# A change to a kernel

A Trainium2 kernel in Tile for eight cores. Each change is traced through the code before it is run; then its result is given, and at the end why.

## The inputs

From the reference program:

~~~python
kernel_name = 'mk_sandwich_d1_jaxref_r4_d56d23'
~~~

The reference program's inputs, by name, type and shape, before any split over the cores:

~~~text
L0_attn_x: bfloat16 [4, 1024, 512]
L0_attn_Wq: bfloat16 [512, 512]
L0_attn_Wk: bfloat16 [512, 128]
L0_attn_Wv: bfloat16 [512, 128]
L0_attn_Wo: bfloat16 [512, 512]
L0_ffn_gate_w: bfloat16 [64, 512]
L0_ffn_gate_up_proj: bfloat16 [64, 512, 384]
L0_ffn_down_proj: bfloat16 [64, 192, 512]
L0_ffn_shared_gate_w: bfloat16 [384, 512]
L0_ffn_shared_up_w: bfloat16 [384, 512]
L0_ffn_shared_down_w: bfloat16 [512, 384]
~~~

## The kernel

This version passes the check below.

~~~python
import numpy as np
import concourse.bass as bass
import concourse.tile as tile
from concourse import mybir
from concourse.kernels.custom_comms.mesh import tile_mesh_allgather_device, tile_mesh_alltoall_device
G = [list(range(8))]
W8 = ("core_a", "core_b", "hbm")
BF = mybir.dt.bfloat16
F32 = mybir.dt.float32
I32 = mybir.dt.int32
U32 = mybir.dt.uint32
ALU = mybir.AluOpType
ACTF = mybir.ActivationFunctionType
AX = mybir.AxisListType
NB, S, D, E, CAP, I_, SI = 4, 1024, 512, 64, 128, 192, 384
T = NB * S
EPS = 1e-5
def input_shard_spec():
    return {
        "L0_attn_x": (None, W8, None),
        "L0_attn_Wq": (None, W8),
        "L0_attn_Wk": (None, W8),
        "L0_attn_Wv": (None, W8),
        "L0_ffn_gate_up_proj": (W8, None, None),
        "L0_ffn_down_proj": (W8, None, None),
    }
def _tables():
    import ml_dtypes
    bf = ml_dtypes.bfloat16
    inv = 1.0 / 10000.0 ** (np.arange(8, dtype=np.float32) / 8)
    fr = np.outer(np.arange(S, dtype=np.float32), inv)
    c, s = np.cos(fr), np.sin(fr)
    rope = np.zeros((128, S), np.float32)
    for h in range(4):
        for d in range(16):
            rope[32 * h + d] = c[:, d // 2]
            rope[32 * h + 16 + d] = (-1.0 if d % 2 == 0 else 1.0) * s[:, d // 2]
    ident = np.eye(128, dtype=np.float32)
    tri = (np.arange(128)[:, None] <= np.arange(128)[None, :]).astype(np.float32)
    rep = np.zeros((128, 128), np.float32)
    for r in range(32):
        for cc in range(128):
            rep[r, cc] = 1.0 if r % 16 == cc % 16 else 0.0
    selb = np.zeros((128, 8, 128), np.float32)
    for e in range(8):
        for a in range(16):
            for b in range(8):
                selb[e * 16 + a, b, 8 * a + b] = 1.0
    diag = np.zeros((128, 8, 8), np.float32)
    for e in range(8):
        diag[e * 16:(e + 1) * 16, e, :] = 1.0
    iota16 = np.tile(np.arange(16, dtype=np.float32)[None], (128, 1))
    big = np.concatenate([ident, tri, rep, selb.reshape(128, -1), diag.reshape(128, -1), iota16], 1).astype(bf)
    small = np.zeros((128, 40), np.float32)
    small[:, 0] = np.arange(128)
    small[:, 1] = T + 128 + np.arange(128)
    small[:, 8:40] = (np.arange(32) + 1)[None]
    return rope.astype(bf), big, small
def kernel(tc: tile.TileContext, ins: dict, outs: list) -> None:
    nc = tc.nc
    x, wq, wk, wv = (ins["L0_attn_" + k] for k in ("x", "Wq", "Wk", "Wv"))
    wo = ins["L0_attn_Wo"]
    gw, gup, dwn = ins["L0_ffn_gate_w"], ins["L0_ffn_gate_up_proj"], ins["L0_ffn_down_proj"]
    sg, su, sd = ins["L0_ffn_shared_gate_w"], ins["L0_ffn_shared_up_w"], ins["L0_ffn_shared_down_w"]
    out = outs[0][:, :, :].rearrange("b (r p) d -> b p r d", p=128)
    rope_np, big_np, small_np = _tables()
    rope_d = nc.inline_tensor(rope_np, name="rope_tab")
    big_d = nc.inline_tensor(big_np, name="big_tab")
    small_d = nc.inline_tensor(small_np, name="small_tab")
    with (
        tc.sbuf_pool(name="const", bufs=1) as cp,
        tc.sbuf_pool(name="work", bufs=2) as wp,
        tc.sbuf_pool(name="ptile", bufs=5) as pp,
        tc.psum_pool(name="psS", bufs=2) as psS,
        tc.psum_pool(name="psA", bufs=1) as psA,
        tc.psum_pool(name="psM", bufs=3) as psM,
        tc.tile_pool(name="dram", bufs=1, space=bass.MemoryType.DRAM) as dp,
    ):
        xs = cp.tile([128, NB, D], BF, name="xs")
        xv = x[:, :, :].rearrange("b p d -> p b d")
        nc.sync.dma_start(out=xs[:, 0, :], in_=xv[:, 0, :])
        NCB = big_np.shape[1]
        big = cp.tile([128, NCB], BF, name="big")
        nc.scalar.dma_start(out=big[:, 0:384], in_=big_d[:, 0:384])
        wqs = cp.tile([128, 4, 64], BF, name="wqs")
        nc.scalar.dma_start(out=wqs[:], in_=wq[:, :].rearrange("(k p) c -> p k c", p=128))
        for b in range(1, NB):
            nc.sync.dma_start(out=xs[:, b, :], in_=xv[:, b, :])
        ident, tri, rep = big[:, 0:128], big[:, 128:256], big[0:32, 256:384]
        selb = big[:, 384:384 + 1024].rearrange("p (b s) -> p b s", b=8)
        diag = big[:, 1408:1408 + 64]
        iota16 = big[:, 1472:1488]
        wks = cp.tile([128, 4, 16], BF, name="wks")
        nc.scalar.dma_start(out=wks[:], in_=wk[:, :].rearrange("(k p) c -> p k c", p=128))
        wb = cp.tile([128, 4, 48], BF, name="wb")
        nc.scalar.dma_start(out=wb[:, :, 32:48], in_=wv[:, :].rearrange("(k p) c -> p k c", p=128))
        rope = cp.tile([128, S], BF, name="rope")
        nc.scalar.dma_start(out=rope[:], in_=rope_d[:, :])
        ropk = cp.tile([48, S], BF, name="ropk")
        nc.scalar.dma_start(out=ropk[0:32, :], in_=rope_d[0:32, :])
        mhalf = cp.tile([128, 4], F32, name="mhalf")
        nc.gpsimd.memset(mhalf[:], -0.5)
        nc.vector.memset(ropk[32:48, :], 1.0)
        wa = cp.tile([128, 4, 4, 32], BF, name="wa")
        wqv = wqs[:].rearrange("p k (h d) -> p (k h) d", h=4)
        wav = wa[:].rearrange("p k h d -> p (k h) d")
        nc.gpsimd.tensor_copy(wav[:, :, 0:16], wqv)
        nc.gpsimd.tensor_copy(wav[:, :, 16:32:2], wqv[:, :, 1:16:2])
        nc.gpsimd.tensor_copy(wav[:, :, 17:32:2], wqv[:, :, 0:16:2])
        nc.gpsimd.tensor_copy(wb[:, :, 0:16], wks[:])
        nc.gpsimd.tensor_copy(wb[:, :, 16:32:2], wks[:, :, 1:16:2])
        nc.gpsimd.tensor_copy(wb[:, :, 17:32:2], wks[:, :, 0:16:2])
        xtab = dp.tile([T + 128, D], BF, name="xtab")
        ptabs = [dp.tile([T + 128, D], BF, name="ptab0"), dp.tile([T + 128, D], BF, name="ptab1")]
        def misc(shape, dt):
            return psM.tile(shape, dt, name="m", tag="m")
        def rstd(var, n, name):
            r = wp.tile([128, n], F32, name=name)
            ve = wp.tile([128, n], F32, name=name + "e")
            nc.vector.tensor_scalar(ve[:], var, EPS, None, ALU.add)
            nc.gpsimd.tensor_tensor(r[:], ve[:], mhalf[:, 0:n], ALU.pow)
            return r
        def lnstats(src, name):
            st = wp.tile([128, 6], F32, name=name + "s")
            nc.vector.bn_stats(st[:], src)
            mv = wp.tile([128, 2], F32, name=name + "mv")
            nc.vector.bn_aggr(mv[:], st[:])
            return mv, rstd(mv[:, 1:2], 1, name + "r")
        def transpose4(src, name, bufs=2):
            ps = misc([128, 4, 128], BF)
            for k in range(4):
                nc.tensor.transpose(ps[:, k, :], src[:, 128 * k:128 * k + 128], ident)
            o = wp.tile([128, 4, 128], BF, name=name, bufs=bufs)
            nc.vector.tensor_copy(o[:], ps[:])
            return o
        state = [dict() for _ in range(NB)]
        mv0 = cp.tile([128, NB, 2], F32, name="mv0")
        r0 = cp.tile([128, NB], F32, name="r0")
        ve0 = cp.tile([128, NB], F32, name="ve0")
        xTs = []
        for grp in ((0,), (1, 2, 3)):
            lo, hi = grp[0], grp[-1] + 1
            for b in grp:
                st6 = wp.tile([128, 6], F32, name="st6")
                nc.vector.bn_stats(st6[:], xs[:, b, :])
                nc.vector.bn_aggr(mv0[:, b, :], st6[:])
            nc.vector.tensor_scalar(ve0[:, lo:hi], mv0[:, lo:hi, 1], EPS, None, ALU.add)
            nc.gpsimd.tensor_tensor(r0[:, lo:hi], ve0[:, lo:hi], mhalf[:, lo:hi], ALU.pow)
            for b in grp:
                xn = wp.tile([128, D], BF, name="xn")
                nc.vector.tensor_scalar(xn[:], xs[:, b, :], mv0[:, b, 0:1], r0[:, b:b + 1], ALU.subtract, ALU.mult)
                xTs.append(transpose4(xn, "xT", bufs=4))
        for b in range(NB):
            xall = wp.tile([128, 8, 512], BF, name="xall", tag="b8", bufs=4)
            tile_mesh_allgather_device(tc, xall[:], xTs[b][:].rearrange("p k t -> p (k t)"),
                                       "R p f -> S p R f", replica_groups=G)
            state[b]["xall"] = xall
        xl = state[3]["xall"]
        small = cp.tile([128, 40], F32, name="small")
        wos = cp.tile([128, 4, D], BF, name="wos")
        gws = cp.tile([64, D], BF, name="gws")
        sgs = [pp.tile([128, D], BF, name=f"sg{c}", tag="xg", bufs=10) for c in range(3)]
        sus = [pp.tile([128, D], BF, name=f"su{c}", tag="xg", bufs=10) for c in range(3)]
        sds = [pp.tile([128, SI], BF, name=f"sd{c}", tag="xg", bufs=10) for c in range(4)]
        gus = cp.tile([128, 8, 4, SI], BF, name="gus")
        dns = cp.tile([96, 8, 2, D], BF, name="dns")
        zer = cp.tile([128, 1, D], BF, name="zer")
        ones = cp.tile([128, 128], BF, name="ones")
        nc.gpsimd.memset(ones[:], 1.0)
        nc.gpsimd.memset(zer[:], 0.0)
        vps = []
        for b in range(NB):
            vp = cp.tile([128, 8, 32], BF, name=f"vp{b}")
            nc.vector.memset(vp[:], 0.0)
            nc.vector.memset(vp[:, :, 16:17], 1.0)
            vps.append(vp)
        rounds = [(0, 3), (3, 1)]
        sentinel = dp.tile([128, 2], BF, name="sentinel")
        hold = nc.sync.dma_start(out=sentinel[:, :], in_=xl[:, 7, 0:2])
        with tc.issue_after(hold.ins):
            nc.sync.dma_start(out=big[:, 384:NCB], in_=big_d[:, 384:NCB])
            nc.sync.dma_start(out=small[:], in_=small_d[:, :])
            nc.sync.dma_start(out=gws[:], in_=gw[:, :])
            for k in range(4):
                nc.sync.dma_start(out=wos[:, k], in_=wo[128 * k:128 * k + 128, :])
            for c in range(3):
                nc.sync.dma_start(out=sgs[c][:], in_=sg[128 * c:128 * c + 128, :])
                nc.sync.dma_start(out=sus[c][:], in_=su[128 * c:128 * c + 128, :])
            for c in range(4):
                nc.sync.dma_start(out=sds[c][:], in_=sd[128 * c:128 * c + 128, :])
            for e in range(8):
                for k in range(4):
                    nc.sync.dma_start(out=gus[:, e, k], in_=gup[e, 128 * k:128 * k + 128, :])
                for k in range(2):
                    nc.sync.dma_start(out=dns[:, e, k], in_=dwn[e, 96 * k:96 * k + 96, :])
            nc.sync.dma_start(out=xtab[T:T + 128, :], in_=zer[:, 0, :])
            for r, (b0, nb) in enumerate(rounds):
                for i in range(4 * b0, 4 * (b0 + nb)):
                    nc.sync.dma_start(
                        out=ptabs[r][256 * i:256 * (i + 1), :].rearrange("(k p) d -> p k d", p=128),
                        in_=zer[:].to_broadcast([128, 2, D]))
                nc.sync.dma_start(out=ptabs[r][T:T + 128, :], in_=zer[:, 0, :])
        sgT = cp.tile([128, 4, SI], BF, name="sgT")
        suT = cp.tile([128, 4, SI], BF, name="suT")
        sdT = cp.tile([128, 3, D], BF, name="sdT")
        gwT = cp.tile([128, 4, E], BF, name="gwT")
        def wT_gate():
            ps = misc([128, 4, 64], BF)
            for k in range(4):
                nc.tensor.transpose(ps[:, k, :], gws[:, 128 * k:128 * k + 128], ident[0:64, 0:64])
            nc.vector.tensor_copy(gwT[:], ps[:])
        def wT_up(src, dst, k):
            ps = misc([128, 3, 128], BF)
            for c in range(3):
                nc.tensor.transpose(ps[:, c, :], src[c][:, 128 * k:128 * k + 128], ident)
            nc.vector.tensor_copy(dst[:, k, :], ps[:].rearrange("p c t -> p (c t)"))
        def wT_down(k):
            ps = misc([128, 4, 128], BF)
            for c in range(4):
                nc.tensor.transpose(ps[:, c, :], sds[c][:, 128 * k:128 * k + 128], ident)
            nc.vector.tensor_copy(sdT[:, k, :], ps[:].rearrange("p c t -> p (c t)"))
        def qkv_units(b):
            st = state[b]
            st["qp"] = wp.tile([128, S], BF, name="qp")
            st["kb"] = wp.tile([48, S], BF, name="kb")
            st["kp"] = wp.tile([128, S], BF, name="kp")
            def kv(n):
                xa = st["xall"][:].rearrange("p r (k t) -> p k r t", k=4)
                sl = slice(512 * n, 512 * n + 512)
                pb = misc([48, 512], F32)
                for k in range(4):
                    nc.tensor.matmul(pb[:].rearrange("p (r t) -> p r t", r=4), wb[:, k, :],
                                     xa[:, k, 4 * n:4 * n + 4, :], start=(k == 0), stop=(k == 3))
                nc.vector.tensor_tensor(st["kb"][:, sl], pb[:], ropk[:, sl], ALU.mult)
            def q(n):
                xa = st["xall"][:].rearrange("p r (k t) -> p k r t", k=4)
                sl = slice(512 * n, 512 * n + 512)
                ps = misc([128, 512], F32)
                for k in range(4):
                    nc.tensor.matmul(ps[:].rearrange("p (r t) -> p r t", r=4), wa[:, k].rearrange("p h d -> p (h d)"),
                                     xa[:, k, 4 * n:4 * n + 4, :], start=(k == 0), stop=(k == 3))
                nc.vector.tensor_tensor(st["qp"][:, sl], ps[:], rope[:, sl], ALU.mult)
            def krep(n):
                sl = slice(512 * n, 512 * n + 512)
                pk = misc([128, 512], F32)
                nc.tensor.matmul(pk[:], rep, st["kb"][0:32, sl], start=True, stop=True)
                nc.vector.tensor_copy(st["kp"][:, sl], pk[:])
            def vrow(n):
                pv = misc([128, 4, 16], F32)
                for j in range(4):
                    jj = 4 * n + j
                    nc.tensor.matmul(pv[:, j, :], st["kb"][32:48, 128 * jj:128 * jj + 128], ident[32:48, 32:48],
                                     start=True, stop=True)
                nc.vector.tensor_copy(vps[b][:, 4 * n:4 * n + 4, 0:16], pv[:])
            return [lambda: kv(0), lambda: q(0), lambda: (krep(0), vrow(0)),
                    lambda: kv(1), lambda: q(1), lambda: (krep(1), vrow(1))]
        steps = []
        for b in range(NB):
            for J in range(2):
                js = [4 * J + i for i in range(4)] + list(range(4 * J))
                for n, j in enumerate(js):
                    steps.append((b, J, j, n == 0, n == len(js) - 1))
        accs = {}
        def s_exp(b, J, j, first, last):
            st = state[b]
            qp, kp = st["qp"], st["kp"]
            qo = 128 * max(0, j - 4 * J)
            pts = []
            for hp in range(2):
                sp = psS.tile([128, 2, 512], F32, name="sp", tag="sp")
                for hh in range(2):
                    h = 2 * hp + hh
                    hs = slice(32 * h, 32 * h + 32)
                    nc.tensor.matmul(sp[:, hh, qo:512], kp[hs, 128 * j:128 * j + 128],
                                     qp[hs, 512 * J + qo:512 * J + 512], start=True, stop=True)
                pt = pp.tile([128, 2, 512], BF, name="pt", bufs=5)
                nc.scalar.activation(pt[:, :, qo:512], sp[:, :, qo:512], ACTF.Exp, scale=0.25)
                if j >= 4 * J:
                    nc.vector.tensor_tensor(pt[:, :, qo:qo + 128], pt[:, :, qo:qo + 128],
                                            tri.unsqueeze(1).to_broadcast([128, 2, 128]), ALU.mult)
                pts.append(pt)
            return pts, qo
        def pv_step(b, J, j, first, last, pts, qo):
            if first:
                accs[(b, J)] = psA.tile([128, 512], F32, name="acc", tag="acc")
            acc = accs[(b, J)]
            for h in range(4):
                nc.tensor.matmul(acc[32 * h:32 * h + 32, qo:512], vps[b][:, j, :], pts[h // 2][:, h % 2, qo:512],
                                 start=first, stop=last, skip_group_check=True)
            if not last:
                return
            if "on" not in state[b]:
                state[b]["on"] = wp.tile([128, 8, 4, 16], BF, name="on")
            on = state[b]["on"]
            asb = wp.tile([128, 512], BF, name="asb")
            nc.vector.tensor_copy(asb[:], acc[:])
            ps = misc([128, 4, 4, 32], F32)
            for i in range(4):
                nc.tensor.matmul(ps[:, i].rearrange("p h d -> p (h d)"), asb[:, 128 * i:128 * i + 128], ident,
                                 start=True, stop=True)
            rc = wp.tile([128, 4, 4, 1], F32, name="rc")
            nc.vector.reciprocal(rc[:], ps[:, :, :, 16:17])
            nc.vector.tensor_tensor(on[:, 4 * J:4 * J + 4], ps[:, :, :, 0:16],
                                    rc[:].to_broadcast([128, 4, 4, 16]), ALU.mult)
            if J == 1:
                of = wp.tile([128, 8, 64], BF, name="of")
                tile_mesh_alltoall_device(tc, of[:], on[:].rearrange("p i h d -> p i (h d)"), replica_groups=G)
                state[b]["of"] = of
        mws = cp.tile([128, NB, 8, 16], BF, name="mws")
        def post_units(b):
            st = state[b]
            def u1():
                st["oT"] = transpose4(st["of"][:].rearrange("p r f -> p (r f)"), "oT")
            def u2():
                ps = misc([128, 512], F32)
                for k in range(4):
                    nc.tensor.matmul(ps[:], st["oT"][:, k, :], wos[:, k, :], start=(k == 0), stop=(k == 3))
                st["mv"], st["r"] = lnstats(ps[:], "lna")
                st["y"] = ps
            def u3():
                z = cp.tile([128, D], F32, name=f"z{b}")
                nc.vector.scalar_tensor_tensor(z[:], st["y"][:], st["r"][:], xs[:, b, :], ALU.mult, ALU.add)
                st["z"] = z
                st["mv2"], st["r2"] = lnstats(z[:], "lnb")
                mr = cp.tile([128, 1], F32, name=f"mr{b}")
                nc.gpsimd.tensor_tensor(mr[:], st["mv"][:, 0:1], st["r"][:], ALU.mult)
                st["mr"] = mr
            def u4():
                xn2 = wp.tile([128, D], BF, name="xn2")
                nc.vector.tensor_scalar(xn2[:], st["z"][:], st["mv2"][:, 0:1], st["r2"][:], ALU.subtract, ALU.mult)
                st["x2T"] = transpose4(xn2, "x2T")
                tile_mesh_allgather_device(
                    tc, xtab[S * b:S * b + S, :].rearrange("(r p) f -> p r f", p=128), xn2[:],
                    "R p f -> S p R f", replica_groups=G)
            def u5():
                pg = misc([128, E], F32)
                for k in range(4):
                    nc.tensor.matmul(pg[:], st["x2T"][:, k, :], gwT[:, k, :], start=(k == 0), stop=(k == 3))
                lg = wp.tile([128, E + 2], F32, name="lg")
                nc.vector.memset(lg[:, E:E + 2], -3.0e38)
                nc.vector.tensor_copy(lg[:, 0:E], pg[:])
                m8 = wp.tile([128, 8], F32, name="m8")
                nc.vector.max(m8[:], lg[:, 0:E])
                nm = wp.tile([128, 1], F32, name="nm")
                nc.vector.tensor_scalar(nm[:], m8[:, 0:1], -1.0, None, ALU.mult)
                nc.vector.memset(m8[:, 6:8], -3.0e38)
                lr = wp.tile([128, E + 2], F32, name="lr")
                nc.vector.match_replace(lr[:], m8[:], lg[:], 3.0e38)
                mw = wp.tile([128, 8, 16], BF, name="mw")
                lrv = lr[:, 0:E].rearrange("p (r e) -> p r e", r=8)
                nc.vector.tensor_scalar(mw[:, :, 0:8], lrv, 1.0e38, None, ALU.is_ge)
                ex = wp.tile([128, E], F32, name="ex")
                es = wp.tile([128, 1], F32, name="es")
                nc.scalar.activation(ex[:], lg[:, 0:E], ACTF.Exp, bias=nm[:], accum_out=es[:])
                st["mw"], st["ex"], st["es"] = mw, ex, es
            def u6():
                mw = st["mw"]
                rs = wp.tile([128, 1], F32, name="rs")
                nc.vector.reciprocal(rs[:], st["es"][:])
                nc.vector.scalar_tensor_tensor(mw[:, :, 8:16], st["ex"][:].rearrange("p (r e) -> p r e", r=8), rs[:],
                                               mw[:, :, 0:8], ALU.mult, ALU.mult)
                tile_mesh_alltoall_device(tc, mws[:, b], mw[:], replica_groups=G)
            return [u1, u2, u3, u4, u5, u6]
        def shared_units(b):
            st = state[b]
            def s1():
                st["pgt"] = misc([128, 3, 128], F32)
                for c in range(3):
                    for k in range(4):
                        nc.tensor.matmul(st["pgt"][:, c, :], sgT[:, k, 128 * c:128 * c + 128], st["x2T"][:, k, :],
                                         start=(k == 0), stop=(k == 3))
                th = wp.tile([128, 3, 128], F32, name="th", bufs=1)
                nc.scalar.activation(th[:], st["pgt"][:], ACTF.Tanh, scale=0.5)
                st["th"] = th
            def s2():
                put = misc([128, 3, 128], F32)
                for c in range(3):
                    for k in range(4):
                        nc.tensor.matmul(put[:, c, :], suT[:, k, 128 * c:128 * c + 128], st["x2T"][:, k, :],
                                         start=(k == 0), stop=(k == 3))
                tg = wp.tile([128, 3, 128], F32, name="tg", bufs=1)
                nc.vector.scalar_tensor_tensor(tg[:], st["th"][:], 1.0, st["pgt"][:], ALU.add, ALU.mult)
                hs = cp.tile([128, 3, 128], BF, name=f"hs{b}")
                nc.vector.scalar_tensor_tensor(hs[:], tg[:], 0.5, put[:], ALU.mult, ALU.mult)
                st["hs"] = hs
            return [s1, s2]
        msum = [None]
        def route_units(b, tail):
            st = state[b]
            M = mws[:, b]
            big_eng = nc.vector if tail else nc.gpsimd
            def r1():
                C = misc([128, 8, 8], F32)
                nc.tensor.matmul(C[:], tri, M[:, :, 0:8], start=True, stop=False, skip_group_check=True)
                if b:
                    nc.tensor.matmul(C[:], ones[:], msum[0][:].unsqueeze(1).to_broadcast([128, 8, 8]),
                                     start=False, stop=False, skip_group_check=True)
                for t in range(7):
                    n = 7 - t
                    nc.tensor.matmul(C[:, t + 1:8, :], ones[:], M[:, t:t + 1, 0:8].to_broadcast([128, n, 8]),
                                     start=False, stop=(t == 6), skip_group_check=True)
                pos = wp.tile([128, 8, 8], I32, name="pos")
                nc.vector.tensor_tensor(pos[:], C[:], M[:, :, 0:8], ALU.mult)
                nc.vector.tensor_scalar(pos[:], pos[:], 1, None, ALU.subtract)
                hl_i = wp.tile([128, 2, 64], I32, name="hli")
                pf = pos[:].rearrange("p t e -> p (t e)")
                nc.vector.tensor_scalar(hl_i[:, 0], pf, 3, None, ALU.arith_shift_right)
                nc.vector.tensor_scalar(hl_i[:, 1], pf, 7, None, ALU.bitwise_and)
                hl = wp.tile([128, 2, 64], BF, name="hl")
                nc.vector.tensor_copy(hl[:], hl_i[:])
                st["hl"] = hl
                if b + 1 < NB:
                    with nc.allow_low_precision("counts up to 32 are exact in bf16"):
                        ms = wp.tile([128, 8], BF, name="ms")
                        nc.vector.tensor_reduce(ms[:], M[:, :, 0:8].rearrange("p t e -> p e t"), AX.X, ALU.add)
                        if b:
                            nc.vector.tensor_tensor(ms[:], ms[:], msum[0][:], ALU.add)
                    msum[0] = ms
            def r2():
                hl = st["hl"]
                HI = wp.tile([128, 64, 16], BF, name="HI", bufs=3)
                nc.vector.tensor_tensor(HI[:], hl[:, 0].unsqueeze(2).to_broadcast([128, 64, 16]),
                                      iota16.unsqueeze(1).to_broadcast([128, 64, 16]), ALU.is_equal)
                LO = wp.tile([128, 64, 8], BF, name="LO")
                nc.vector.tensor_tensor(LO[:], hl[:, 1].unsqueeze(2).to_broadcast([128, 64, 8]),
                                      iota16[:, 0:8].unsqueeze(1).to_broadcast([128, 64, 8]), ALU.is_equal)
                LV = wp.tile([128, 8, 3, 8, 8], BF, name="LV", bufs=3)
                LOt = LO[:].rearrange("p (t e) b -> p t (e b)", t=8)
                big_eng.tensor_tensor(LV[:, :, 0].rearrange("p t e b -> p t (e b)"), LOt,
                                      small[:, 8 + 8 * b:16 + 8 * b].unsqueeze(2).to_broadcast([128, 8, 64]), ALU.mult)
                nc.vector.tensor_scalar(LV[:, :, 1].rearrange("p t e b -> p t (e b)"), LOt, small[:, 0:1], None, ALU.mult)
                big_eng.tensor_tensor(LV[:, :, 2], LO[:].rearrange("p (t e) b -> p t e b", t=8),
                                      M[:, :, 8:16].unsqueeze(3).to_broadcast([128, 8, 8, 8]), ALU.mult)
                st["HI"], st["LV"] = HI, LV
            return [r1, r2]
        def slots(b0, nb):
            Gp = misc([128, 3, 64], F32)
            n = 0
            for b in range(b0, b0 + nb):
                HIt = state[b]["HI"][:].rearrange("p (t e) a -> p t (e a)", t=8)
                LV = state[b]["LV"]
                for t in range(8):
                    nc.tensor.matmul(Gp[:], HIt[:, t, :], LV[:, t].rearrange("p v e b -> p v (e b)"),
                                     start=(n == 0), stop=(n == 8 * nb - 1))
                    n += 1
            gm = wp.tile([128, 3, 64], BF, name="gm")
            nc.vector.tensor_tensor(gm[:], Gp[:], diag.unsqueeze(1).to_broadcast([128, 3, 64]), ALU.mult)
            R = misc([128, 3, 8], F32)
            gmv = gm[:].rearrange("p v (e b) -> p b v e", b=8)
            for bb in range(8):
                nc.tensor.matmul(R[:], selb[:, bb, :], gmv[:, bb], start=(bb == 0), stop=(bb == 7))
            rs = wp.tile([128, 3, 8], F32, name="rsb")
            nc.vector.tensor_copy(rs[:], R[:])
            inv = wp.tile([128, 8], F32, name="inv")
            nc.vector.tensor_scalar(inv[:], rs[:, 0], 0.5, small[:, 1:2], ALU.is_lt, ALU.mult)
            ia = wp.tile([128, 8], F32, name="ia")
            nc.vector.scalar_tensor_tensor(ia[:], rs[:, 0], 128.0, rs[:, 1], ALU.mult, ALU.add)
            idx = wp.tile([128, 8], U32, name="idx")
            nc.vector.scalar_tensor_tensor(idx[:], ia[:], -128.0, inv[:], ALU.add, ALU.add)
            wsl = wp.tile([128, 8], F32, name="wsl")
            nc.vector.tensor_scalar(wsl[:], rs[:, 2], 0.5, None, ALU.mult)
            xgs = []
            for e in range(8):
                xg = pp.tile([128, D], BF, name="xg", tag="xg", bufs=10)
                nc.gpsimd.indirect_dma_start(xg[:], None, xtab[:, :], bass.IndirectOffsetOnAxis(ap=idx[:, e:e + 1], axis=0))
                xgs.append(xg)
            return idx, wsl, xgs
        def expert(r, e, sl, tail):
            idx, wsl, xgs = sl
            xgT = transpose4(xgs[e], "xgT")
            if tail:
                sp = psS.tile([128, 2, 512], F32, name="spx", tag="sp")
                ps = sp[0:96, 0, :].rearrange("p (c t) -> p c t", c=4)
                po = sp[:, 1, :]
            else:
                pst = misc([96, 4, 128], F32)
                ps = pst[:]
            for c in range(4):
                for k in range(4):
                    nc.tensor.matmul(ps[:, c, :], gus[:, e, k, 96 * c:96 * c + 96], xgT[:, k, :],
                                     start=(k == 0), stop=(k == 3))
            th = wp.tile([96, 2, 128], F32, name="eth")
            nc.scalar.activation(th[:], ps[:, 0:2, :], ACTF.Tanh, scale=0.5)
            tg = wp.tile([96, 2, 128], F32, name="etg")
            nc.vector.scalar_tensor_tensor(tg[:], th[:], 1.0, ps[:, 0:2, :], ALU.add, ALU.mult)
            hd = wp.tile([96, 2, 128], BF, name="ehd")
            nc.vector.tensor_tensor(hd[:], tg[:], ps[:, 2:4, :], ALU.mult)
            if not tail:
                pot = misc([128, 512], F32)
                po = pot[:]
            for c in range(2):
                nc.tensor.matmul(po, hd[:, c, :], dns[:, e, c, :], start=(c == 0), stop=(c == 1))
            eo = pp.tile([128, D], BF, name="eo", bufs=3)
            if tail:
                nc.scalar.activation(eo[:], po, ACTF.Copy, scale=wsl[:, e:e + 1])
            else:
                nc.vector.tensor_scalar(eo[:], po, wsl[:, e:e + 1], None, ALU.mult)
            nc.gpsimd.indirect_dma_start(ptabs[r][:, :], bass.IndirectOffsetOnAxis(ap=idx[:, e:e + 1], axis=0),
                                         eo[:], None, compute_op=ALU.add)
        def final(r, b):
            st = state[b]
            pr = wp.tile([128, 8, D], BF, name="pr", tag="b8", bufs=4)
            tile_mesh_alltoall_device(tc, pr[:], ptabs[r][S * b:S * b + S, :].rearrange("(r p) f -> p r f", p=128),
                                      replica_groups=G)
            ps = misc([128, 512], F32)
            for k in range(3):
                nc.tensor.matmul(ps[:], st["hs"][:, k, :], sdT[:, k, :], start=(k == 0), stop=False)
            for q in range(8):
                nc.tensor.matmul(ps[:], ident, pr[:, q, :], start=False, stop=(q == 7))
            mv, rr = lnstats(ps[:], "lnf")
            y = wp.tile([128, D], F32, name="y")
            nc.vector.scalar_tensor_tensor(y[:], ps[:], rr[:], st["z"][:], ALU.mult, ALU.add)
            cc = wp.tile([128, 1], F32, name="cc")
            nc.vector.scalar_tensor_tensor(cc[:], mv[:, 0:1], rr[:], st["mr"][:], ALU.mult, ALU.add)
            yo = wp.tile([128, D], BF, name="yo")
            nc.vector.tensor_scalar(yo[:], y[:], cc[:], None, ALU.subtract)
            ya = wp.tile([128, 8, D], BF, name="ya", tag="b8", bufs=4)
            tile_mesh_allgather_device(tc, ya[:], yo[:], "R p f -> S p R f", replica_groups=G)
            nc.sync.dma_start(out=out[b], in_=ya[:])
        fill = {}
        def put(g, fns):
            fill.setdefault(g, []).extend(fns)
        wunits = [wT_gate] + [lambda s_=s_, d_=d_, k=k: wT_up(s_, d_, k) for s_, d_ in ((sgs, sgT), (sus, suT)) for k in range(4)]
        wunits += [lambda k=k: wT_down(k) for k in range(3)]
        for n, u in enumerate(qkv_units(1)):
            put(4 + n, [u])
        for n, u in enumerate(wunits):
            put(12 + n // 2, [u])
        for b in (1, 2, 3):
            for n, u in enumerate(post_units(b - 1)):
                put(12 * b + 3 + n, [u])
            for n, u in enumerate(shared_units(b - 1)):
                put(12 * b + 9 + n, [u])
            if b < 3:
                for k, u in zip((1, 2, 5, 7, 10, 11), qkv_units(b + 1)):
                    put(12 * b + k, [u])
                for n, u in enumerate(route_units(b - 1, False)):
                    put(12 * b + 12 + n, [u])
        r2u = route_units(2, False)
        eng = {mybir.EngineType.PE, mybir.EngineType.Activation, mybir.EngineType.DVE, mybir.EngineType.Pool}
        with tc.manual_schedule(engines=eng):
            for u in qkv_units(0):
                u()
            prev = None
            for i, stp in enumerate(steps):
                cur = (stp, s_exp(*stp))
                if prev is not None:
                    pv_step(*prev[0], *prev[1])
                for f in fill.get(i, []):
                    f()
                prev = cur
            pv_step(*prev[0], *prev[1])
        for u in post_units(3):
            u()
        r3u = route_units(3, True)
        for u in r2u:
            u()
        sl1 = slots(0, 3)
        for u in r3u:
            u()
        sl2 = slots(3, 1)
        for e in range(8):
            expert(0, e, sl1, False)
        for u in shared_units(3):
            u()
        for e in range(8):
            expert(1, e, sl2, True)
        for b in range(3):
            final(0, b)
        final(1, 3)
~~~

## The check

Each version is built for the chip and then run in the instruction-level simulator with its race detector on. The run must end, and the outputs must be finite and agree with the reference within bounds. A version can fail by a data race, a semaphore race, a deadlock, NaN or inf, wrong values, a read of memory that it has not written, or a refusal by the build. The simulator fills memory that was never written with NaN and refuses most reads of bytes that still belong to an earlier tile. Tile gives a tile its slot at its first write; tiles of one tag take their slots in the order in which the code first writes them, while other ready work may be reordered; a deadlock over slots is found when the kernel is built.

## Change 1, to the kernel above

~~~diff
--- before.py
+++ after.py
@@ -252,8 +252,8 @@
                     nc.tensor.matmul(pv[:, j, :], st["kb"][32:48, 128 * jj:128 * jj + 128], ident[32:48, 32:48],
                                      start=True, stop=True)
                 nc.vector.tensor_copy(vps[b][:, 4 * n:4 * n + 4, 0:16], pv[:])
-            return [lambda: kv(0), lambda: q(0), lambda: (krep(0), vrow(0)),
-                    lambda: kv(1), lambda: q(1), lambda: (krep(1), vrow(1))]
+            return [(0, .85, .6, lambda: kv(0)), (0, .85, .6, lambda: q(0)), (1, .45, .73, lambda: (krep(0), vrow(0))),
+                    (0, .85, .6, lambda: kv(1)), (0, .85, .6, lambda: q(1)), (1, .45, .73, lambda: (krep(1), vrow(1)))]
         steps = []
         for b in range(NB):
             for J in range(2):
@@ -275,11 +275,13 @@
                                      qp[hs, 512 * J + qo:512 * J + 512], start=True, stop=True)
                 pt = pp.tile([128, 2, 512], BF, name="pt", bufs=5)
                 nc.scalar.activation(pt[:, :, qo:512], sp[:, :, qo:512], ACTF.Exp, scale=0.25)
-                if j >= 4 * J:
+                pts.append(pt)
+            return pts, qo
+        def mask_step(b, J, j, first, last, pts, qo):
+            if j >= 4 * J:
+                for pt in pts:
                     nc.vector.tensor_tensor(pt[:, :, qo:qo + 128], pt[:, :, qo:qo + 128],
                                             tri.unsqueeze(1).to_broadcast([128, 2, 128]), ALU.mult)
-                pts.append(pt)
-            return pts, qo
         def pv_step(b, J, j, first, last, pts, qo):
             if first:
                 accs[(b, J)] = psA.tile([128, 512], F32, name="acc", tag="acc")
@@ -287,13 +289,15 @@
             for h in range(4):
                 nc.tensor.matmul(acc[32 * h:32 * h + 32, qo:512], vps[b][:, j, :], pts[h // 2][:, h % 2, qo:512],
                                  start=first, stop=last, skip_group_check=True)
-            if not last:
-                return
-            if "on" not in state[b]:
-                state[b]["on"] = wp.tile([128, 8, 4, 16], BF, name="on")
-            on = state[b]["on"]
-            asb = wp.tile([128, 512], BF, name="asb")
-            nc.vector.tensor_copy(asb[:], acc[:])
+            if last:
+                asb = wp.tile([128, 512], BF, name="asb")
+                nc.vector.tensor_copy(asb[:], acc[:])
+                state[b]["asb"] = asb
+        def norm_out(b, J):
+            st = state[b]
+            if "on" not in st:
+                st["on"] = wp.tile([128, 8, 4, 16], BF, name="on")
+            on, asb = st["on"], st["asb"]
             ps = misc([128, 4, 4, 32], F32)
             for i in range(4):
                 nc.tensor.matmul(ps[:, i].rearrange("p h d -> p (h d)"), asb[:, 128 * i:128 * i + 128], ident,
@@ -305,7 +309,7 @@
             if J == 1:
                 of = wp.tile([128, 8, 64], BF, name="of")
                 tile_mesh_alltoall_device(tc, of[:], on[:].rearrange("p i h d -> p i (h d)"), replica_groups=G)
-                state[b]["of"] = of
+                st["of"] = of
         mws = cp.tile([128, NB, 8, 16], BF, name="mws")
         def post_units(b):
             st = state[b]
@@ -328,10 +332,12 @@
             def u4():
                 xn2 = wp.tile([128, D], BF, name="xn2")
                 nc.vector.tensor_scalar(xn2[:], st["z"][:], st["mv2"][:, 0:1], st["r2"][:], ALU.subtract, ALU.mult)
-                st["x2T"] = transpose4(xn2, "x2T")
+                st["xn2"] = xn2
                 tile_mesh_allgather_device(
                     tc, xtab[S * b:S * b + S, :].rearrange("(r p) f -> p r f", p=128), xn2[:],
                     "R p f -> S p R f", replica_groups=G)
+            def u4b():
+                st["x2T"] = transpose4(st["xn2"], "x2T")
             def u5():
                 pg = misc([128, E], F32)
                 for k in range(4):
@@ -360,7 +366,7 @@
                 nc.vector.scalar_tensor_tensor(mw[:, :, 8:16], st["ex"][:].rearrange("p (r e) -> p r e", r=8), rs[:],
                                                mw[:, :, 0:8], ALU.mult, ALU.mult)
                 tile_mesh_alltoall_device(tc, mws[:, b], mw[:], replica_groups=G)
-            return [u1, u2, u3, u4, u5, u6]
+            return [(0, .22, .33, u1), (1.2, .85, .75, u2), (1.5, 0, 1.35, u3), (1.5, 0, .46, u4), (1.2, .22, .33, u4b), (1.2, .15, .75, u5), (1.5, 0, .3, u6)]
         def shared_units(b):
             st = state[b]
             def s1():
@@ -383,7 +389,7 @@
                 hs = cp.tile([128, 3, 128], BF, name=f"hs{b}")
                 nc.vector.scalar_tensor_tensor(hs[:], tg[:], 0.5, put[:], ALU.mult, ALU.mult)
                 st["hs"] = hs
-            return [s1, s2]
+            return [(1, .65, 0, s1), (1.2, .65, .94, s2)]
         msum = [None]
         def route_units(b, tail):
             st = state[b]
@@ -416,11 +422,14 @@
                         if b:
                             nc.vector.tensor_tensor(ms[:], ms[:], msum[0][:], ALU.add)
                     msum[0] = ms
-            def r2():
+            def r2a():
                 hl = st["hl"]
                 HI = wp.tile([128, 64, 16], BF, name="HI", bufs=3)
                 nc.vector.tensor_tensor(HI[:], hl[:, 0].unsqueeze(2).to_broadcast([128, 64, 16]),
                                       iota16.unsqueeze(1).to_broadcast([128, 64, 16]), ALU.is_equal)
+                st["HI"] = HI
+            def r2():
+                HI, hl = st["HI"], st["hl"]
                 LO = wp.tile([128, 64, 8], BF, name="LO")
                 nc.vector.tensor_tensor(LO[:], hl[:, 1].unsqueeze(2).to_broadcast([128, 64, 8]),
                                       iota16[:, 0:8].unsqueeze(1).to_broadcast([128, 64, 8]), ALU.is_equal)
@@ -432,7 +441,7 @@
                 big_eng.tensor_tensor(LV[:, :, 2], LO[:].rearrange("p (t e) b -> p t e b", t=8),
                                       M[:, :, 8:16].unsqueeze(3).to_broadcast([128, 8, 8, 8]), ALU.mult)
                 st["HI"], st["LV"] = HI, LV
-            return [r1, r2]
+            return [(4.5, .3, .8, r1), (1, 0, 1.1, r2a), (.5, 0, .8, r2)]
         def slots(b0, nb):
             Gp = misc([128, 3, 64], F32)
             n = 0
@@ -517,52 +526,71 @@
             ya = wp.tile([128, 8, D], BF, name="ya", tag="b8", bufs=4)
             tile_mesh_allgather_device(tc, ya[:], yo[:], "R p f -> S p R f", replica_groups=G)
             nc.sync.dma_start(out=out[b], in_=ya[:])
-        fill = {}
-        def put(g, fns):
-            fill.setdefault(g, []).extend(fns)
-        wunits = [wT_gate] + [lambda s_=s_, d_=d_, k=k: wT_up(s_, d_, k) for s_, d_ in ((sgs, sgT), (sus, suT)) for k in range(4)]
-        wunits += [lambda k=k: wT_down(k) for k in range(3)]
-        for n, u in enumerate(qkv_units(1)):
-            put(4 + n, [u])
-        for n, u in enumerate(wunits):
-            put(12 + n // 2, [u])
-        for b in (1, 2, 3):
-            for n, u in enumerate(post_units(b - 1)):
-                put(12 * b + 3 + n, [u])
-            for n, u in enumerate(shared_units(b - 1)):
-                put(12 * b + 9 + n, [u])
-            if b < 3:
-                for k, u in zip((1, 2, 5, 7, 10, 11), qkv_units(b + 1)):
-                    put(12 * b + k, [u])
-                for n, u in enumerate(route_units(b - 1, False)):
-                    put(12 * b + 12 + n, [u])
-        r2u = route_units(2, False)
+        class Chain:
+            def __init__(self, units, start=0.0):
+                self.u, self.ready = list(units), start + units[0][0]
+        def run_chains(chains, now, pe, dve, force=()):
+            for ch in list(chains):
+                while ch.u and (ch in force or (ch.ready <= now and pe > 0 and dve > 0)):
+                    _, p, d, fn = ch.u.pop(0)
+                    fn()
+                    pe -= p
+                    dve -= d
+                    if ch.u:
+                        ch.ready = now + ch.u[0][0]
+                        if ch.u[0][0] > 0 and ch not in force:
+                            break
+            return pe, dve
+        wunits = [(0, .15, .3, wT_gate)]
+        wunits += [(0, .2, .3, lambda s_=s_, d_=d_, k=k: wT_up(s_, d_, k)) for s_, d_ in ((sgs, sgT), (sus, suT)) for k in range(4)]
+        wunits += [(0, .22, .35, lambda k=k: wT_down(k)) for k in range(3)]
+        dur = [1.8, 1.4, .95, .55, 1.8, 1.4, .95, .55, 1.8, 1.8, 1.8, 1.8]
         eng = {mybir.EngineType.PE, mybir.EngineType.Activation, mybir.EngineType.DVE, mybir.EngineType.Pool}
         with tc.manual_schedule(engines=eng):
             for u in qkv_units(0):
-                u()
+                u[3]()
+            now, pe, dve = 0.0, 0.0, 0.0
+            qch = Chain(qkv_units(1), 6.0)
+            wch = Chain(wunits, 18.0)
+            low = [wch]
             prev = None
             for i, stp in enumerate(steps):
+                b, J, j, first, last = stp
+                k = i % 12
+                if k == 0 and b:
+                    run_chains([qch], now, 0, 0, force=[qch])
+                    if b + 1 < NB:
+                        qch = Chain(qkv_units(b + 1), now)
+                    low = low + [Chain(post_units(b - 1) + shared_units(b - 1) + route_units(b - 1, False), now + 4.0)]
                 cur = (stp, s_exp(*stp))
+                norm = None
                 if prev is not None:
                     pv_step(*prev[0], *prev[1])
-                for f in fill.get(i, []):
-                    f()
+                    if prev[0][4]:
+                        norm = prev[0][:2]
+                pe = min(pe, 1.0) + .55 * dur[k]
+                dve = min(dve, 1.0) + .75 * dur[k]
+                pe, dve = run_chains([qch] + low, now, pe, dve)
+                low = [c for c in low if c.u]
+                mask_step(*stp, *cur[1])
+                if norm:
+                    norm_out(*norm)
+                    pe, dve = pe - .25, dve - 1.0
+                now += dur[k]
                 prev = cur
             pv_step(*prev[0], *prev[1])
+            norm_out(3, 1)
+            run_chains(low, now, 0, 0, force=low)
         for u in post_units(3):
-            u()
-        r3u = route_units(3, True)
-        for u in r2u:
-            u()
+            u[3]()
         sl1 = slots(0, 3)
-        for u in r3u:
-            u()
+        for u in route_units(3, True):
+            u[3]()
         sl2 = slots(3, 1)
         for e in range(8):
             expert(0, e, sl1, False)
         for u in shared_units(3):
-            u()
+            u[3]()
         for e in range(8):
             expert(1, e, sl2, True)
         for b in range(3):
~~~

### Trace

1. Hunks in order.
- `qkv_units` returns tuples (delay, PE cost, DVE cost, fn); the bodies are unchanged.
- The causal mask moves from `s_exp` to `mask_step`, touching `pt[:, :, qo:qo+128]`.
- `pv_step` now ends at the `asb` copy. `norm_out` takes the identity matmuls, `on` and the all-to-all into `of`.
- `u4` is split into `u4` (write `xn2`, gather) and `u4b` (transpose into `x2T`).
- `post_units`, `shared_units` and `route_units` return tuples. `r2` is split into `r2a` (`HI`) and `r2` (`LO`, `LV`).
- The fixed `fill` table becomes `Chain`/`run_chains` with budgets. Routing of batch 2 moves inside the manual schedule, and tail callers use `u[3]()`.
- Tags touched: `m` (3 PSUM slots), `pt` (5), `acc` (1), and `wp` tags of 1, 2 or 3 slots. No new tag and no new shape appears.

2. Is the mask applied before the value matmul? In iteration i the order is `s_exp(i)`, `pv_step(i-1)`, chains, `mask_step(i)`; `pv_step(i)` comes in iteration i+1, or after the loop for step 47. `cur[1]` is `(pts, qo)`, so `mask_step(*stp, *cur[1])` receives seven arguments, as declared. Diagonal tiles are therefore masked before every read, and Tile tracks the in-place write. Live `pt` tiles peak at four of five: two from step i-1 and two from step i.

3. `acc` has one slot. For step 3 (J=0, last), `pv_step` runs at i=4 and copies `acc` to `asb` at once. The next `acc` is first written at i=5, after that copy in the code. `norm` is set in the same iteration and `norm_out` runs at its end, so `st["asb"]` belongs to the right J. For step 47, `norm_out(3, 1)` follows the loop directly. `on` is created at J=0 and reused at J=1.

4. Can `u1` ask for `st["of"]` before it exists? At i=12 the chain for batch 0 gets ready time `now + 4.0`, while `norm_out(0,1)` runs at the end of that same iteration. Since 4.0 exceeds the current `now`, `u1` cannot run there. The same holds at i=24 and i=36. For batch 3, `norm_out(3,1)` precedes `post_units(3)`. Closed.

5. Is q/k/v of batch b complete before `s_exp(b)`? At `k == 0 and b`, `run_chains([qch], now, 0, 0, force=[qch])` drains the whole chain before `s_exp`. The `ch in force` test holds by identity, and the break is skipped for forced chains. `qp`, `kb` and `kp` have two slots. Batch b+1 reuses batch b-1's, whose last readers (`s_exp` of b-1 for `qp` and `kp`, `krep` and `vrow` of b-1 for `kb`) are already emitted.

6. Nothing forces `wch` ahead of `u5`, `s1` and `s2`, which read `gwT`, `sgT`, `suT`. Could a post chain overtake it? `wch` is first in `low`, is ready at 18.0, and all its delays are zero. Once ready it leaves the while loop only when empty or when `pe` or `dve` is not positive, and then no later chain can run either. The first post chain is ready at 16.6 + 4.0 = 20.6, later than 18.0. So all twelve weight units precede every post unit. The budgets by hand agree: gate at i=16, four ups by i=18's middle, the last down at i=20 (now 26.0), then `u1(0)` at i=21 (now 27.8). `wT_down` is read only in `final`.

7. `msum` passes between chains: does `r1(0)` precede `r1(1)`? Running the budgets onward:
- `u2(0)` at i=22, `u3(0)` at i=23, `u4(0)` at i=24, `u4b(0)` at i=28, `u5(0)` at i=29, `u6(0)` at i=31.
- `s1(0)` at i=33 and `s2(0)` at i=34 (now 46.2). `r1(0)` is ready at 50.7 and runs at i=37 (51.6).
- Chain 1: `u1` at i=30, `u2` at i=32, `u3` at i=33, `u5` at i=36, `u6` at i=37, `s1` at i=38, `s2` at i=40 (54.5). `r1(1)` is not ready before 59.0.
- Chain 2 starts `u1` at i=40, and its `r1` needs far more delay. The final force drains `low` in list order, so 1 precedes 2.

The order 0, 1, 2 holds, and `msum[0]` is never `None` where `if b` reads it. `route_units(3, True)` follows.

8. PSUM tag `m`: `y` is held from `u2` to `u3`, and `pgt` from `s1` to `s2`. Could held tiles starve PE? At i=32 `u2(1)` takes a slot; at i=33 `s1(0)` takes a second; `u3(1)` in the same iteration frees the first. At i=34 `s2(0)` takes `put` beside `pgt`. Between `s1(1)` (i=38) and `s2(1)` (i=40) no other `m` tile is written: i=39 has only `r2(0)`, and at i=40 chain 1 goes before `u1(2)` and `norm_out`. At most two are held with a third free, so no cycle arises, even if slots were strictly rotated. The forced tail is sequential.

9. Two-slot `wp` tiles over longer lives:
- `x2T(2)` replaces `x2T(0)`, whose last reader `s2(0)` is at i=34, before `u4b(2)`. `x2T(3)` needs `s2(1)`, emitted at i=40.
- `of(2)` at i=36 follows `u1(0)` at i=21.
- `th` has one slot: `s2(0)` at i=34 precedes `s1(1)` at i=38.
- `ms(2)` replaces `ms(0)`, last read in `r1(1)`.
- `hl` and `LO` are consumed inside the chain in order.
- `HI` and `LV` have three slots for batches 0 to 2. `slots(0, 3)` is emitted before `route_units(3, True)` writes a fourth.

10. Same-engine neighbours: ACT runs `exp(i)`, then any chain activation. `s1`'s Tanh waits only for PE work already emitted, and PE's `m` slots are freed by DVE work already emitted. Batch 2's `big_eng` work on `LV` still goes to `nc.gpsimd` on SBUF operands only, which respects the rule in the Trainium skill's PSUM page that GpSimd cannot touch PSUM. The internals of the mesh helpers are not printed. Their inputs keep the same producers, and every core builds the same order.

11. Names: `st["xn2"]` is written in `u4` before `u4b`; `st["HI"]` in `r2a` before `r2`. All `u[3]()` index four-element tuples. `dur` has twelve entries for `i % 12`. No dangling use of `r2u`, `r3u` or `fill` remains.

12. The riskiest new access is PE reading `gwT`/`sgT`, now ordered only by chain priority; `low = [wch]` together with the zero delays and the shared budget test closes it. The `msum` order is the next risk and holds by the hand run. No fault was found, so the forecast is a pass.

Verdict before the run: it passes the check (chance of passing: 89 in 100).

### Result

The version passed the check.

## Why change 1 passed

A near version read memory that it had not written, or went out of bounds:

~~~text
concourse.bass_interp.WorkerFailure: Worker process crashed during simulation: 1 (exit code 1), 2 (exit code 1), 3 (exit code 1), 4 (exit code 1), 5 (exit code 1), 6 (exit code 1), 7 (exit code 1), 8 (exit code 1)
Worker 1 raised RuntimeError: Attempt to read data for sbuf tensor mws_349 (id: 59) accessed memory that's uninitialized
(The other workers' errors are in this exception's `raised`, and on stderr.)
~~~

From that version to this one:

~~~diff
--- before.py
+++ after.py
@@ -562,5 +562,5 @@
                     if b + 1 < NB:
                         qch = Chain(qkv_units(b + 1), now)
-                    low = low + [Chain(post_units(b - 1) + shared_units(b - 1), now + 4.0)]
+                    low = low + [Chain(post_units(b - 1) + shared_units(b - 1) + route_units(b - 1, False), now + 4.0)]
                 cur = (stp, s_exp(*stp))
                 norm = None
@@ -578,6 +578,4 @@
                     pe, dve = pe - .25, dve - 1.0
                 now += dur[k]
-                if b and k == 9:
-                    low.append(Chain(route_units(b - 1, False), now))
                 prev = cur
             pv_step(*prev[0], *prev[1])
~~~

The easiest break is `r1` reading `mws[:, b]` before `u6` fills it through `tile_mesh_alltoall_device(tc, mws[:, b], mw[:], ...)`. The rule comes from the code: `run_chains` orders units inside one `Chain`, but without `force` two chains are ordered only by ready times, list position and budgets. One line keeps the order: `low = low + [Chain(post_units(b - 1) + shared_units(b - 1) + route_units(b - 1, False), now + 4.0)]`. `run_chains` pops a chain's units from the front, so `r1` always follows `u6`.

The near version gave routing its own chain, `low.append(Chain(route_units(b - 1, False), now))` at `k == 9`. Counted by hand for batch 0, that chain is appended at i=21 with `now` = 29.6 and is ready at 34.1. At i=30 (`now` = 41.1) `u6(0)` is not ready until 41.2, both budgets are still positive (about .70 and .24), and the routing chain precedes chain 1 in `low`. So `r1(0)` is emitted at i=30; it leaves the DVE budget at about -.56, i=31 raises that only to -.15, and `u6(0)` is emitted only at i=32.

Tile can make a read wait only for a write already traced, hence the message: `sbuf tensor mws_349` "accessed memory that's uninitialized". The message names the tensor, not the reader; `r1(0)` is the likely one.

On a chip. No chip run of this version is shown, and a pass in the simulator leaves that open.

The trace in hindsight. The outcome was right, but the deciding risk was never posed as a question: no step asks who writes `mws` before `r1`. Step 7 comes closest; its placings of `u6(0)` at i=31 and `r1(0)` at i=37 recount correctly, but serve only the `msum` order. Step 12 then ranks `gwT`/`sgT` and `msum` as the main risks.

Step 10 is false in "waits only for PE work": `th` has `bufs=1`, so `s1`'s Tanh also waits for DVE's read of the previous `th` in `s2`, which is already emitted. The conclusion stands.

Step 4 gives a false reason in "4.0 exceeds the current `now`": at i=12 `now` is 16.6. What keeps `u1` out is that its ready time, `now + 4.0`, is later than `now`, so that conclusion stands too.

Step 10 rested on unprinted mesh helpers; the pass settles that doubt in the simulator only. The pass likewise settles the slot and `msum` doubts of steps 7 to 9.

To carry over. When a fixed emission table becomes several budgeted chains, list every tile that one chain writes and another reads, and check that the emission order is forced by one chain, by `force`, or by list priority together with an earlier ready time and zero delays (as for `wch`), not by list priority alone or by ready times that happen to fit.
